# A change to a kernel

A Trainium2 kernel in raw Bass. Each change is traced through the code before it is run; then its result is given, and at the end why.

## The inputs

From the reference program:

~~~python
kernel_name = 'mk_flamingo_gated_d1_seqx_r4_2a2c68'
~~~

The reference program's inputs, by name, type and shape:

~~~text
x: float32 [4, 1024, 256]
ctx_1024: float32 [4, 77, 256]
g_xattn: float32 [1]
g_ffn: float32 [1]
L0_xattn_W_q: float32 [256, 256]
L0_xattn_b_q: float32 [256]
L0_xattn_W_k: float32 [256, 256]
L0_xattn_b_k: float32 [256]
L0_xattn_W_v: float32 [256, 256]
L0_xattn_b_v: float32 [256]
L0_xattn_W_o: float32 [256, 256]
L0_xattn_b_o: float32 [256]
L0_ffn_ln_g: float32 [256]
L0_ffn_ln_b: float32 [256]
L0_ffn_Wr: float32 [256, 7]
L0_ffn_W1: float32 [7, 256, 1024]
L0_ffn_W3: float32 [7, 256, 1024]
L0_ffn_W2: float32 [7, 1024, 256]
L0_ffn_W1s: float32 [256, 1024]
L0_ffn_W3s: float32 [256, 1024]
L0_ffn_W2s: float32 [1024, 256]
~~~

## The kernel

This version passes the check below. Parts that the changes do not touch are left out, as marked.

~~~python
from contextlib import ExitStack
import concourse.bass as bass
import concourse.mybir as mybir
F32 = mybir.dt.float32
F32R = mybir.dt.float32r
I32 = mybir.dt.int32
U32 = mybir.dt.uint32
ALU = mybir.AluOpType
ACT = mybir.ActivationFunctionType
AX = mybir.AxisListType
P = 128
B, S, D = 4, 1024, 256
SK = 77
H, DH = 16, 16
FF = 1024
E = 7
CAP = 732
EPS = 1e-5
T = B * S
N = 512
TT = N // P
NB = T // N
KD = D // P
NF = FF // P
NPAIR = H // 2
NG = 2
SLOT = 2 * DH
RT = 122
NR = CAP // RT
HALF = CAP // 2
NTT = T // P
NSL = E * NR
WCOLS = KD * FF
PIECE = 512
NPIECE = 3 * WCOLS // PIECE
# ... lines 36 to 46 stand in the diff
    def __init__(self, i, c):
        self.i, self.c = i, c
        self.n = i * 2 + c
    def at(self, n):
        return isinstance(self.n, int) and self.n == n
    def next(self):
        return Turn(self.i, 1) if self.c == 0 else Turn(self.i + 1, 0)
    def prev(self):
        return Turn(self.i, 0) if self.c == 1 else Turn(self.i - 1, 1)
def first_period(do, b):
# ... lines 57 to 68 left out
    do("transpose_x", n)
    do("maxima", b, 2)
# ... lines 71 to 76 stand in the diff
        do("scores", b, half)
    do("stack", n)
# ... lines 79 to 84 left out
    do("maxima_T", n)
    do("stack_maxima", n)
# ... lines 87 to 92 stand in the diff
    def nxt(step, *args):
        do(step, n, *args)
    def up(k):
        do("up", f, k)
# ... lines 97 to 109 stand in the diff
    up(2)
    do("project", b)
# ... lines 112 to 119 left out
    up(4)
    down(2)
    do("logits", b)
# ... lines 123 to 128 stand in the diff
    down(4)
    down(5)
    nxt("maxima", 3)
# ... lines 132 to 139 stand in the diff
    down(7)
    do("shared_out", f)
def last_period(do, b):
    f = b.prev()
    def up(n, e=f):
# ... lines 145 to 153 stand in the diff
    do("project", b)
# ... lines 155 to 161 left out
    up(5)
    do("logits", b)
# ... lines 164 to 193 stand in the diff
    def do(step, *args):
        if step in steps:
            steps[step](*args)
# ... lines 197 to 216 left out
    return p % 4 // 2
# ... lines 218 to 227 stand in the diff
    if b.at(1):
# ... lines 229 to 236 left out
class Steps:
    def __init__(self, eng, sem, base):
        self.eng, self.sem, self.base, self.k = eng, sem, base, 0
    def did(self, ins):
        self.k += 1
        ins.then_inc(self.sem, 1)
    def wait(self):
        self.eng.wait_ge(self.sem, self.base + self.k)
def build(nc, a, out):
# ... lines 246 to 248 left out
    def sb(name, shape, dt=F32):
        return ctx.enter_context(nc.sbuf_tensor(name, shape, dt))
    KB = 256
    AR = sb("split_operands", [P, 142 * KB], F32R)
    def ar(off_kb, *dims):
        n = 1
        for d in dims:
            n *= d
        v = AR[:, off_kb * KB:off_kb * KB + n]
        names = "abcd"[:len(dims)]
        if len(dims) == 1:
            return v
        return v.rearrange(f"p ({' '.join(names)}) -> p {' '.join(names)}", **dict(zip(names, dims)))
    W0 = ar(0, 2, 3, WCOLS)
    W1_ = ar(48, 2, 3, WCOLS)
# ... lines 264 to 269 left out
    hTs = [ar(130, 2, KD, N), ar(106, 2, KD, N)]
    gT = ar(114, 2, RING, N)
# ... lines 272 to 274 left out
    wrs = sb("router_split", [P, KD, 2 * E], F32R)
# ... lines 276 to 287 left out
    prob = [af(8, 2, N), af(12, 2, N), af(20, 2, N), sb("probabilities", [P, 2, N])]
# ... lines 289 to 297 left out
    stage = [af(0, WCOLS), af(8, WCOLS)]
    xg = [af(16, NR, D), af(22, NR, D)]
    ye = af(28, NR, D)
    rc = sb("recip_den", [P, N])
# ... lines 302 to 304 left out
    ctx_f = af(36, KD, B, SK)
# ... lines 306 to 313 stand in the diff
    bk = sb("bias_k", [P, KD])
    lng = sb("ln_gain", [P, KD])
    lnb = sb("ln_bias", [P, KD])
# ... lines 317 to 328 left out
    tabg = sb("gather_table", [P, NSL], I32)
    tabs = sb("scatter_table", [P, NSL], I32)
    tabw = sb("gate_table", [P, NSL])
    gidx = [sb("gather_now0", [P, NR], I32), sb("gather_now1", [P, NR], I32)]
    sidx = [sb("scatter_now0", [P, NR], I32), sb("scatter_now1", [P, NR], I32)]
    gw = [sb("gates_now0", [P, NR]), sb("gates_now1", [P, NR])]
# ... lines 335 to 371 stand in the diff
    stage_loaded = [sig["stage_loaded0"], sig["stage_loaded1"]]
    shared_loaded = [sig[f"shared_loaded{j}"] for j in range(3)]
    x_loaded = [sig["x_loaded0"], sig["x_loaded1"]]
    out_stored = [sig["out_stored0"], sig["out_stored1"]]
# ... lines 376 to 387 left out
    def matrix(e, m):
        buf = (e.c + m) % 2
        order = [(0, 0), (0, 2), (1, 1)] if buf == 0 else [(0, 1), (1, 0), (1, 2)]
        before = 16 if buf == 0 else 0
        return buf, (e.i * 3 + order.index((e.c, m)) + 1) * 16 + before
    def q_of(b):
        return hTs[0] if b.at(0) else qT
    def apart(eng):
        eng.sem_inc(sig["passed"], 1)
# ... lines 397 to 511 left out
    def _(pool):
        st = Steps(pool, sig["pool_const"], 0)
        def do(ins):
            st.did(ins)
            st.wait()
# ... lines 517 to 523 left out
        do(pool.affine_select(out=kneg, in_=kneg.bitcast(F32), compare_op=ALU.not_equal, fill=-1.0, base=0,
                              pattern=[[-1, H], [0, SK]], channel_multiplier=1))
# ... lines 526 to 528 left out
        do(pool.affine_select(out=lower[:, :], in_=mones[:, :], compare_op=ALU.is_gt, fill=0.0, base=0,
                              pattern=[[1, P]], channel_multiplier=-1))
# ... lines 531 to 573 left out
        def norm2(b):
            pool.wait_ge(sig["rstd2_ready"], b.n)
            pool.wait_ge(sig["mv2_ready"], b.n + 1)
            apart(pool)
            pool.tensor_scalar(vs[1][:, :], mv[1][:, :, 1], 1.0 + EPS, EPS * EPS, ALU.mult, ALU.add)\
# ... lines 579 to 615 stand in the diff
            for t in range(NR):
                pool.indirect_dma_start(xg[e.c][0:RT, t, :], None, zscr,
# ... lines 618 to 627 stand in the diff
            for half in range(2):
                if half == 1 and has_second_next(e):
                    pool.wait_ge(sig["xeT_ready"], (e.n + 1) * 2 * KD)
                    gather(e.next().next())
                pool.wait_ge(sig["acc_done"], T // P + (e.n * 2 + half + 1) * (NR // 2))
# ... lines 633 to 641 left out
    def _(act):
# ... lines 643 to 705 left out
        def attention_hi(b):
            act.wait_ge(sig["attn_done"], (b.n + 1) * NG)
            act.copy(q_of(b)[:, 0, 1], att[:, 1]).then_inc(sig["ah_ready"], 1)
        def transpose_z(b):
            for k in range(KD):
                act.wait_ge(sig["zT_ready"], b.n * KD + k + 1)
                act.activation(hTs[b.c][:, 0, k], bank[z_bank(b) + k][:, :], ACT.Identity, bias=lnb[:, k:k + 1],
# ... lines 713 to 719 stand in the diff
        def up(b, f):
            if f >= 1:
                hidden_hi(b, f - 1)
            act.wait_ge(sig["a_ready"], b.n * NF + f + 1)
            if f >= 2:
                act.wait_ge(sig["gmul_done"], b.n * NF + f - 1)
            act.activation(sil[f % 2], bank[2 * f % 3][:, :], ACT.Silu).then_inc(sig["sil_done"], 1)
        def last_hidden(b):
            hidden_hi(b, NF - 1)
        def split_piece(e, n):
# ... lines 730 to 734 left out
            act.copy(dst, stage[buf][:, j * PIECE:(j + 1) * PIECE]).then_inc(sig["wsplit_hi"], 1)
        def xe_hi(e, g):
            k, half = g % KD, g // KD
            ps = bank[XE_BANK[g] if e.at(0) else 7]
# ... lines 739 to 768 stand in the diff
            for n in range(2 * NF + 1):
                if n >= 1:
                    act.wait_ge(sig["gmul_done"], base + n)
                    act.copy(gT[:, 0, (n - 1) % RING, 0:HALF], gf[:, (n - 1) % 2, 0:HALF]).then_inc(sig["gh_ready"], 1)
                if n < 2 * NF:
                    act.wait_ge(sig["a_ready"], base + n + 1)
# ... lines 775 to 782 left out
    def _(dve):
# ... lines 784 to 822 left out
            st = Steps(dve, sig["dve_s1"], b.n * 7)
# ... lines 824 to 859 left out
            st = Steps(dve, sig["dve_s2"], b.n * 7)
# ... lines 861 to 877 left out
        def transpose_z(b):
            for k in range(KD):
                dve.wait_ge(sig["hl_ready"], b.n * KD + k)
                dve.wait_ge(sig["hh_ready"], b.n * KD + k + 1)
                dve.tensor_scalar(hf[:, :], bank[z_bank(b) + k][:, :], lng[:, k:k + 1], lnb[:, k:k + 1], ALU.mult, ALU.add)\
                   .then_inc(sig["hf_ready"], 1)
                dve.wait_ge(sig["hf_ready"], b.n * KD + k + 1)
                dve.tensor_tensor(hTs[b.c][:, 1, k], hf[:, :], hTs[b.c][:, 0, k].bitcast(F32), ALU.subtract)\
# ... lines 886 to 893 stand in the diff
               .then_inc(sig["gl_ready"], 1)
        def up(b, f):
            if f >= 1:
                hidden_lo(b, f - 1)
            dve.wait_ge(sig["b_ready"], b.n * NF + f + 1)
            dve.wait_ge(sig["sil_done"], b.n * NF + f + 1)
            if f >= 2:
# ... lines 901 to 906 stand in the diff
            for t in range(TT):
                dve.wait_ge(sig["acc_ready"], b.n * TT + t // 2 * 2 + 2)
# ... lines 909 to 992 stand in the diff
            ps = bank[XE_BANK[g] if e.at(0) else 7]
            dve.wait_ge(sig["xe_lo"], e.n * 4 + g)
            dve.wait_ge(sig["xe_hi"], e.n * 4 + g + 1)
            dve.tensor_scalar(hf[:, 0:HALF], ps[:, 0:HALF], lng[:, k:k + 1], lnb[:, k:k + 1], ALU.mult, ALU.add)\
               .then_inc(sig["xe_f"], 1)
# ... lines 998 to 1010 stand in the diff
            dve.tensor_copy(gw[e.c][0:RT, :], tabw[0:RT, bass.ds(e.n * NR, NR)]).then_inc(sig["gw_ready"], 1)
        def split_piece(e, n):
            m, j = n // 4, n % 4
            buf, _ = matrix(e, m)
            dve.wait_ge(sig["wsplit_hi"], e.n * NPIECE + 4 * NSTEP0 + n + 1)
            w = W1_ if e.c == 0 else W0
            cols = slice(j * PIECE, (j + 1) * PIECE)
            dve.tensor_tensor(w[:, 1, m, cols], stage[buf][:, cols], w[:, 0, m, cols].bitcast(F32), ALU.subtract)\
               .then_inc(sig["wsplit_lo"], 1)
        def y_out(e, half):
# ... lines 1021 to 1026 stand in the diff
                dve.tensor_scalar(ye[0:RT, r, :], bank[4 + t][0:RT, 0:D], gw[e.c][0:RT, r:r + 1], None, ALU.mult)\
                   .then_inc(sig["acc_done"], 1)
        def expert(e):
            base = NB * NF + e.n * 2 * NF
            dve.wait_ge(sig["acc_done"], T // P + e.n * NR)
# ... lines 1032 to 1035 left out
            for n in range(2 * NF + 1):
# ... lines 1037 to 1041 left out
                if n < 2 * NF:
# ... lines 1043 to 1045 left out
                    dve.tensor_tensor(gf[:, n % 2, 0:HALF], bank[2 * (n % 2) + 1][:, 0:HALF], sil[n % 2][:, 0:HALF],
                                      ALU.mult).then_inc(sig["gmul_done"], 1)
                if not e.at(E - 1) and n < NPIECE:
                    split_piece(e.next(), n)
                if not e.at(E - 1) and n in XT_AT:
                    xe_lo(e.next(), XT_AT.index(n))
# ... lines 1052 to 1059 stand in the diff
        def three(o, lhs, rhs, first, last):
            pe.matmul(o, lhs[0], rhs[0], start=first, stop=False)
# ... lines 1062 to 1135 left out
        def maxima_T(b):
            pe.wait_ge(sig["m_done"], (b.n + 1) * TT)
            for t in range(TT):
                mm = pe.transpose(bank[maxT_bank(b)][0:H, t * P:(t + 1) * P], mx[:, t], ident[:, :])
            mm.then_inc(sig["mT_ready"], 1)
        def pv(b, p):
            half = p // 4
            if p == 0:
                if b.at(0):
# ... lines 1145 to 1153 stand in the diff
            s = place_in_tile(p)
            for values in (True, False):
                for q in (p, p + 1):
                    for w in range(2):
                        at = column_tile(q, w)
                        mm = pe.matmul(bank[4 + 2 * half + (0 if values else 1)][at:at + SLOT, :],
# ... lines 1160 to 1177 left out
        def scores(b, half):
# ... lines 1179 to 1190 left out
            else:
# ... lines 1192 to 1199 stand in the diff
                    pe.wait_ge(sig["x1_ready"], b.n * TT + t - banks + 1)
                for k in range(KD):
                    mm = three(bank[project_bank(b, t)][:, 0:D], [q_of(b)[:, j, k, t * P:(t + 1) * P] for j in range(2)],
                               [wat[:, j, 3, k] for j in range(2)], k == 0, k == KD - 1)
                mm.then_inc(sig["oproj_ready"], 1)
        def transpose_z(b):
# ... lines 1206 to 1209 left out
            for k in range(KD):
                for t in range(TT):
                    if k == 0:
                        pe.wait_ge(sig["z_ready"], b.n * TT + t + 1)
                    mm = pe.transpose(bank[z_bank(b) + k][:, t * P:(t + 1) * P], zb[:, t, k * P:(k + 1) * P], ident[:, :])
                mm.then_inc(sig["zT_ready"], 1)
        def logits(b):
            if b.at(0):
                pe.wait_ge(sig["wr_ready"], 1)
# ... lines 1219 to 1232 stand in the diff
                pe.wait_ge(sig["wsplit_lo"], 4 * NSTEP0)
            for w, ready in ((0, sig["a_ready"]), (1, sig["b_ready"])):
                if w == 0 and f >= 2:
                    pe.wait_ge(sig["gmul_done"], b.n * NF + f - 1)
                if w == 1 and f >= 1:
                    pe.wait_ge(sig["sil_done"], b.n * NF + f)
                for k in range(KD):
                    mm = three(bank[(2 * f + w) % 3][:, :],
                               [W0[:, j, w, k * FF + f * P:k * FF + (f + 1) * P] for j in range(2)],
                               [hTs[b.c][:, j, k] for j in range(2)], k == 0, k == KD - 1)
                mm.then_inc(ready, 1)
        def down(b, f):
            pe.wait_ge(sig["gl_ready"], b.n * NF + f + 1)
            for t in range(TT):
# ... lines 1247 to 1250 left out
                pe.matmul(o, lhs[0], rhs[1], start=False, stop=False, skip_group_check=True)
# ... lines 1252 to 1283 stand in the diff
                          "logits_T": logits_T, "up": up, "down": down, "count": count, "place": place,
                          "first_tokens": first_tokens})
        def expert(e):
            base = NB * NF + e.n * 2 * NF
            w = W1_ if e.c == 0 else W0
            def down(n):
                half, f = n // NF, n % NF
# ... lines 1291 to 1344 left out
~~~

## The check

Each version is built for the chip and then run in the instruction-level simulator with its race detector on. The run must end, and the outputs must be finite and agree with the reference within bounds. A version can fail by a data race, a semaphore race, a deadlock, NaN or inf, wrong values, a read of memory that it has not written, or a refusal by the build. The simulator fills memory that was never written with NaN and refuses most reads of bytes that still belong to an earlier tile.

## Change 1, to the kernel above

~~~diff
--- before.py
+++ after.py
@@ -36,11 +36,13 @@
 RING = 4
 NCONST = 8
 NQST = 13
-XE_BANK = (1, 3, 4, 5)
+XE_BANK = (3, 4, 5, 4)
 XT_AT = (6, 8, 10, 12)
-OHB = 4
-OHV = 8
-TABLE_AT = 4
+NCHOOSE = 15
+NSLOTS = 10
+NASSIGN = 2 * TT
+NVAL = 3 * NSL
+POOL_PIECES = 8
 NSTEP0 = WCOLS // PIECE
 MAX_HEADS = ((0, 6), (6, 12), (12, 16))
 class Turn:
@@ -71,6 +73,7 @@
     do("maxima", b, 3)
     do("maxima_T", b)
     do("stack_maxima", b)
+    do("route_const")
     do("queries", n)
     do("first_scores", b)
     for half in range(2):
@@ -87,6 +90,9 @@
     do("norm2", b)
     do("transpose_z", b)
     do("first_scores", n)
+    do("logits", b)
+    do("logits_T", b)
+    do("choose", b)
     do("norm", n.next())
 def period(do, b):
     n, f = b.next(), b.prev()
@@ -97,13 +103,16 @@
     def down(k):
         do("down", f, k)
     nxt("keys")
+    if not b.at(1):
+        do("slots", f)
     do("scores", b, 0)
+    if b.at(1):
+        do("count", f)
+        do("counted", f)
+        do("slots", f)
     do("scores", b, 1)
-    if b.at(1):
-        do("logits", f)
     up(0)
-    if b.at(1):
-        do("logits_T", f)
+    do("place", f)
     do("attention_hi", b)
     up(1)
     nxt("transpose_x")
@@ -123,6 +132,7 @@
     up(5)
     do("logits_T", b)
     down(3)
+    do("choose", b)
     nxt("maxima", 1)
     up(6)
     nxt("maxima", 2)
@@ -132,8 +142,10 @@
     up(7)
     nxt("maxima_T")
     nxt("stack_maxima")
+    do("count", b)
     down(6)
     do("last_hidden", f)
+    do("counted", b)
     nxt("first_scores")
     if not b.at(NB - 2):
         do("norm", n.next())
@@ -145,9 +157,11 @@
         do("up", e, n)
     def down(n, e=f):
         do("down", e, n)
+    do("slots", f)
     do("scores", b, 0)
     do("scores", b, 1)
     up(0)
+    do("place", f)
     up(1)
     do("attention_hi", b)
     up(2)
@@ -164,30 +178,32 @@
     down(3)
     up(6)
     do("logits_T", b)
-    do("choose", 0)
+    do("choose", b)
+    do("first_pieces", 0)
     down(4)
     down(5)
     up(7)
+    do("count", b)
+    do("counted", b)
     down(6)
     do("last_hidden", f)
-    do("choose", 1)
+    do("slots", b)
+    do("first_pieces", 1)
     down(7)
     do("shared_out", f)
-    for k in range(NF):
+    up(0, b)
+    do("place", b)
+    do("table")
+    do("first_pieces", 2)
+    for k in range(1, NF):
         up(k, b)
-        if k == 0:
-            do("count")
-        if k == 1:
-            do("slots")
-        do("place", k, 0)
+        if k == NF - 1:
+            do("first_tokens", 0)
         if k >= 2:
             down(k - 2, b)
-        do("place", k, 1)
-        if k == TABLE_AT:
-            do("table")
     do("last_hidden", b)
-    do("first_tokens")
     down(NF - 2, b)
+    do("first_tokens", 1)
     down(NF - 1, b)
     do("shared_out", b)
 def token_blocks(eng, steps):
@@ -218,10 +234,10 @@
 def feature_at(h):
     p, w = h // 2, h % 2
     return h // 8 * P + column_tile(p, w) + place_in_tile(p) * DH
-def placed(k, part):
-    each = -(-2 * NTT // (2 * (TABLE_AT - 2)))
-    m = 2 * (k - 3) + part
-    return min(max(m, 0) * each, 2 * NTT), min(max(m + 1, 0) * each, 2 * NTT)
+def count_bank(b):
+    return 7 if b.at(0) else 4
+def place_bank(b):
+    return 5 if b.at(NB - 1) else 3
 def max_banks(b, t):
     if b.at(0):
         return (0, 1, 2) if t % 2 else (3, 4, 5)
@@ -306,8 +322,7 @@
     ident = sb("ident", [P, P])
     mones = sb("ones", [P, P])
     lower = sb("earlier_tokens", [P, P])
-    lgall = sb("logit_parts", [P, NTT, 2 * E])
-    lgs = sb("logits_T", [2 * E, N])
+    lgs = prob[3][0:2 * E, 0]
     tbo = af(19, D)
     bvb = af(39, D)[0:SK]
     bq = sb("bias_q", [P, KD])
@@ -335,37 +350,39 @@
     bank = [ctx.enter_context(nc.psum_tensor(f"bank{j}", [P, 512], F32)) for j in range(8)]
     kscr = nc.dram_tensor("k_scratch", (2, D, B * SK), F32).ap()
     zscr = nc.dram_tensor("z_scratch", (T, D), F32).ap()
-    at = {}
-    def rt(region_kb, *dims):
-        n = 1
-        for d in dims:
-            n *= d
-        off = at.get(region_kb, 0)
-        at[region_kb] = off + n
-        v = AF[:, region_kb * KB + off:region_kb * KB + off + n]
-        names = "abcd"[:len(dims)]
-        if len(dims) == 1:
-            return v
-        return v.rearrange(f"p ({' '.join(names)}) -> p {' '.join(names)}", **dict(zip(names, dims)))
-    r_lg, r_tmp, r_em8 = (rt(16, NTT, E) for _ in range(3))
-    r_oh = rt(16, 2, NTT, E)
-    r_tot, r_inc = (rt(16, 2 * NTT, E) for _ in range(2))
-    r_m, r_i, r_g = (rt(24, 2, NTT) for _ in range(3))
-    r_d, r_e2, r_tok = (rt(24, NTT) for _ in range(3))
-    r_pos, r_hi, r_lo, r_ge, r_ones = (rt(24, 2 * NTT) for _ in range(5))
-    r_iota = rt(24, P)
-    r_steps = rt(24, NR)
-    r_row = rc[:, 0:OHB * RT].rearrange("p (a b) -> p a b", a=OHB)
-    r_val = [rt(36, OHV, 2, NSL), rt(44, OHV, 2, NSL)]
-    assert at[16] <= 8 * KB and at[24] <= 4 * KB and at[36] <= 4 * KB
+    r_lg, r_tmp = sb("logits", [P, TT, E]), sb("route_tmp", [P, TT, E])
+    r_em8 = sb("expert_minus_8", [P, E])
+    r_oh = sb("one_hots", [P, 2, TT, E])
+    r_cum = [sb("counts_before0", [P, 2, TT, E]), sb("counts_before1", [P, 2, TT, E])]
+    r_m, r_i = sb("top_values", [P, 2, TT]), sb("top_experts", [P, 2, TT])
+    r_d, r_e2 = sb("top_difference", [P, TT]), sb("top_ratio", [P, TT])
+    r_g, r_gl = sb("gates", [P, 2, TT]), sb("gates_lo", [P, 2, TT])
+    r_gh = sb("gates_hi", [P, 2, TT], F32R)
+    r_tok = sb("token_numbers", [P, 2, TT])
+    r_inc = sb("positions_by_expert", [P, NASSIGN, E])
+    r_reach = sb("steps_reached", [P, NASSIGN, NR - 1])
+    r_pos, r_ge, r_hi, r_lo = (sb(f"slot_{n}", [P, NASSIGN]) for n in ("position", "steps", "column", "row"))
+    r_iota = sb("row_numbers", [P, P])
+    r_steps = sb("step_bounds", [P, NR - 1])
+    r_slot = sb("slot_numbers", [P, NR])
+    r_mask = sb("second_choices", [P, E, NR])
+    r_tab = sb("table_parts", [P, 2, 3, NSL])
+    def one_hot_rows(b):
+        return ar(96, NASSIGN, RT) if b.at(NB - 1) else \
+            gT[:, 0, 2:4].rearrange("p a n -> p (a n)")[:, 0:NASSIGN * RT].rearrange("p (n r) -> p n r", n=NASSIGN)
+    def one_hot_values(b):
+        return ar(100, 2, TT, 3, NSL) if b.at(NB - 1) else \
+            gT[:, 1, 2:4].rearrange("p a n -> p (a n)")[:, 0:NASSIGN * NVAL]\
+            .rearrange("p (c t k s) -> p c t k s", c=2, t=TT, k=3)
     names = """passed consts_loaded bk_loaded ctx_loaded wk_loaded wq_loaded wo_loaded stage_loaded0 stage_loaded1 shared_loaded0 shared_loaded1 shared_loaded2 x_loaded0 x_loaded1 ident_ready zeros_ready ones_ready pool_const
     tanh_done wsplit_hi wsplit_lo tbo_ready ctx_hi ctx_lo wr_hi wr_ready kps_ready k_hi k_lo k_stored vps_ready v_ready
     mv_ready rstd_pre rstd_ready xn_ready xb_ready xT_ready xh_ready xl_ready q_ready qh_ready ql_ready
     qst_loaded qst_rest_loaded kst_loaded kbd_loaded vst_ready m_ready m_done mT_ready mtr_ready
     scores_ready exp_done pv_done recip_done attn_done ah_ready al_ready oproj_ready x1_ready mv2_ready rstd2_pre rstd2_ready
-    z_ready z_stored zT_ready hh_ready hf_ready hl_ready lg_ready lgs_ready lgT_ready lg_done
+    z_ready z_stored zT_ready hh_ready hf_ready hl_ready lg_ready lgs_ready lgT_ready lg_low lg_done
     a_ready b_ready sil_done gmul_done gh_ready gl_ready acc_ready acc_done out_stored0 out_stored1
-    dve_s1 dve_s2 route_step r_onehots r_counts slots_ready rexp_done r_const tab_done oh_row oh_column oh_val oh_used
+    dve_s1 dve_s2 choose_step slot_step table_step r_onehots r_counts counts_read r_totals rexp_done gates_ready r_const
+    oh_row oh_column gate_parts oh_val placed place_added tok_next
     gather_idx gathered0 gathered1 scattered ye_free
     xeT_ready xe_hi xe_f xe_lo sidx_ready gw_ready""".split()
     sig = {n: sem(n) for n in names}
@@ -579,37 +596,49 @@
                 .then_inc(sig["rstd2_pre"], 1)
             pool.wait_ge(sig["rstd2_pre"], b.n + 1)
             pool.tensor_tensor(rstd[1][:, :], vs[1][:, :], nhalf[:, :], ALU.pow).then_inc(sig["rstd2_ready"], 1)
-        def route_const(ch):
-            if ch > 0:
-                return
-            pool.wait_ge(sig["lg_done"], NB)
-            pool.wait_ge(sig["z_stored"], 16 * NB)
-            pool.iota(r_em8, pattern=[[0, NTT], [1, E]], base=-8, channel_multiplier=0,
+        def route_const():
+            for c in range(2):
+                pool.memset(r_cum[c][:, :, :, :], 0.0).then_inc(sig["r_const"], 1)
+            pool.memset(r_tab[:, :, :, :], 0.0).then_inc(sig["r_const"], 1)
+            pool.iota(r_em8[:, :], pattern=[[1, E]], base=-8, channel_multiplier=0,
                       allow_small_or_imprecise_dtypes=True).then_inc(sig["r_const"], 1)
-            pool.iota(r_tok, pattern=[[P, NTT]], base=1, channel_multiplier=1,
+            pool.iota(r_tok[:, :, :], pattern=[[0, 2], [P, TT]], base=1, channel_multiplier=1,
                       allow_small_or_imprecise_dtypes=True).then_inc(sig["r_const"], 1)
-            pool.iota(r_iota, pattern=[[1, P]], base=0, channel_multiplier=0,
+            pool.iota(r_iota[:, :], pattern=[[1, P]], base=0, channel_multiplier=0,
                       allow_small_or_imprecise_dtypes=True).then_inc(sig["r_const"], 1)
-            pool.iota(r_steps, pattern=[[RT, NR]], base=RT, channel_multiplier=0,
+            pool.iota(r_steps[:, :], pattern=[[RT, NR - 1]], base=RT, channel_multiplier=0,
                       allow_small_or_imprecise_dtypes=True).then_inc(sig["r_const"], 1)
-            pool.memset(r_ones, 1.0).then_inc(sig["r_const"], 1)
-            for n in range(NPIECE):
+            pool.iota(r_slot[:, :], pattern=[[RT, NR]], base=0, channel_multiplier=1,
+                      allow_small_or_imprecise_dtypes=True).then_inc(sig["r_const"], 1)
+        def split_pieces(part):
+            for n in range(part * 4, min(part * 4 + 4, POOL_PIECES)):
                 m, j = n // 4, n % 4
                 cols = slice(j * PIECE, (j + 1) * PIECE)
                 pool.wait_ge(sig["wsplit_hi"], 4 * NSTEP0 + n + 1)
                 pool.tensor_tensor(W1_[:, 1, m, cols], stage[matrix(Turn(0, 0), m)[0]][:, cols],
                                    W1_[:, 0, m, cols].bitcast(F32), ALU.subtract).then_inc(sig["wsplit_lo"], 1)
-        def onehot_values():
-            pool.wait_ge(sig["slots_ready"], 1)
-            gall = r_g.rearrange("p c t -> p (c t)")
-            wide = lambda v: v.unsqueeze(2).broadcast_to([P, OHV, NSL])
-            for n in range(0, 2 * NTT, OHV):
-                v = r_val[n // OHV % 2]
-                pool.wait_ge(sig["oh_column"], n // OHV + 1)
-                pool.tensor_tensor(v[:, :, 0], v[:, :, 1], wide(r_tok[:, n % NTT:n % NTT + OHV]), ALU.mult)\
-                    .then_inc(sig["oh_val"], 1)
-                pool.wait_ge(sig["oh_val"], n // OHV * 2 + 1)
-                pool.tensor_tensor(v[:, :, 1], v[:, :, 1], wide(gall[:, n:n + OHV]), ALU.mult).then_inc(sig["oh_val"], 1)
+        def onehot_values(b):
+            wide = lambda v: v.unsqueeze(3).broadcast_to([P, 2, TT, NSL])
+            v = one_hot_values(b)
+            pool.wait_ge(sig["oh_column"], b.n + 1)
+            if b.at(0):
+                pool.wait_ge(sig["r_const"], 8)
+            pool.wait_ge(sig["tok_next"], b.n)
+            pool.tensor_tensor(v[:, :, :, 0], v[:, :, :, 2].bitcast(F32), wide(r_tok[:, :, :]), ALU.mult)\
+                .then_inc(sig["oh_val"], 1)
+            pool.wait_ge(sig["gates_ready"], b.n + 1)
+            apart(pool)
+            pool.tensor_scalar(r_gh[:, :, :], r_g[:, :, :], 1.0, None, ALU.mult).then_inc(sig["gate_parts"], 1)
+            pool.wait_ge(sig["gate_parts"], b.n * 2 + 1)
+            pool.tensor_tensor(r_gl[:, :, :], r_g[:, :, :], r_gh[:, :, :].bitcast(F32), ALU.subtract)\
+                .then_inc(sig["gate_parts"], 1)
+            pool.tensor_tensor(v[:, :, :, 1], v[:, :, :, 2].bitcast(F32), wide(r_gh[:, :, :].bitcast(F32)), ALU.mult)\
+                .then_inc(sig["oh_val"], 1)
+            pool.wait_ge(sig["gate_parts"], b.n * 2 + 2)
+            pool.wait_ge(sig["oh_val"], b.n * 3 + 2)
+            pool.tensor_tensor(v[:, :, :, 2], v[:, :, :, 2].bitcast(F32), wide(r_gl[:, :, :]), ALU.mult)\
+                .then_inc(sig["oh_val"], 1)
+            pool.tensor_scalar(r_tok[:, :, :], r_tok[:, :, :], float(N), None, ALU.add).then_inc(sig["tok_next"], 1)
         def gather(e):
             pool.wait_ge(sig["gather_idx"], e.n + 1)
             apart(pool)
@@ -618,10 +647,12 @@
                                         bass.IndirectOffsetOnAxis(ap=gidx[e.c][0:RT, t:t + 1].bitcast(U32), axis=0))\
                     .then_inc(gathered[e.c], 16)
         def first_gather():
+            pool.wait_ge(sig["z_stored"], 16 * NB)
             gather(Turn(0, 0))
             gather(Turn(0, 1))
         token_blocks(pool, {"norm": norm, "scores": attention_lo, "stack": stationary_values, "norm2": norm2,
-                            "choose": route_const, "slots": onehot_values, "table": first_gather})
+                            "route_const": route_const, "first_pieces": split_pieces, "slots": onehot_values,
+                            "table": first_gather})
         for c in range(2):
             pool.wait_ge(out_stored[c], 16 * NB // 2 + 16 * c)
         def expert(e):
@@ -713,7 +744,7 @@
                                scale=lng[:, k:k + 1]).then_inc(sig["hh_ready"], 1)
         def logits(b):
             act.wait_ge(sig["lg_ready"], b.n + 1)
-            act.copy(lgs[:, :], bank[3 if b.at(0) else 5][0:2 * E, :]).then_inc(sig["lgs_ready"], 1)
+            act.copy(lgs, bank[4 if b.at(0) else 5][0:2 * E, :]).then_inc(sig["lgs_ready"], 1)
         def hidden_hi(b, f):
             act.wait_ge(sig["gmul_done"], b.n * NF + f + 1)
             act.copy(gT[:, 0, f % RING], gf[:, f % 2]).then_inc(sig["gh_ready"], 1)
@@ -739,30 +770,25 @@
             act.wait_ge(sig["xeT_ready"], e.n * 4 + g + 1)
             act.activation(xe[e.c][:, 0, k, half * HALF:(half + 1) * HALF], ps[:, 0:HALF], ACT.Identity,
                            bias=lnb[:, k:k + 1], scale=lng[:, k:k + 1]).then_inc(sig["xe_hi"], 1)
-        def first_pieces(k):
-            for n in range(3 * k, 3 * k + 3):
+        def first_pieces(part):
+            for n in range(4 * part, 4 * part + 4):
                 split_piece(Turn(0, 0), n)
-        def choose(ch):
-            first_pieces(ch)
-        def count():
-            act.wait_ge(sig["r_onehots"], 1)
-            act.activation(r_e2, r_d, ACT.Exp).then_inc(sig["rexp_done"], 1)
-            first_pieces(2)
-        def place(k, part):
-            if k == 1 and part == 0:
-                first_pieces(3)
+        def gate_exps(b):
+            act.wait_ge(sig["r_onehots"], b.n + 1)
+            act.wait_ge(sig["gates_ready"], b.n)
+            act.activation(r_e2[:, :], r_d[:, :], ACT.Exp).then_inc(sig["rexp_done"], 1)
         def store_last(b):
             if b.at(NB - 1):
                 act.wait_ge(sig["acc_done"], NB * TT)
                 act.dma_start(out_rows[b.n], x1[b.c]).then_inc(out_stored[b.c], 16)
-        def first_tokens():
-            for g in range(4):
+        def first_tokens(half):
+            for g in range(2 * half, 2 * half + 2):
                 xe_hi(Turn(0, 0), g)
         token_blocks(act, {"project_keys": project_keys, "project_values": project_values,
                            "first_scores": first_scores, "scores": scores, "attention_hi": attention_hi,
                            "transpose_x": transpose_x, "queries": queries, "maxima_T": maxima_T,
                            "transpose_z": transpose_z, "logits": logits, "up": up, "last_hidden": last_hidden,
-                           "choose": choose, "count": count, "place": place,
+                           "slots": gate_exps, "first_pieces": first_pieces,
                            "first_tokens": first_tokens, "shared_out": store_last})
         def expert(e):
             base = NB * NF + e.n * 2 * NF
@@ -886,8 +912,11 @@
                    .then_inc(sig["hl_ready"], 1)
         def logits_T(b):
             dve.wait_ge(sig["lgT_ready"], b.n + 1)
-            dve.tensor_copy(lgall[:, bass.ds(b.n * TT, TT), :],
-                            bank[3][:, 0:64].rearrange("p (t e) -> p t e", t=TT)[:, :, 0:2 * E]).then_inc(sig["lg_done"], 1)
+            dve.wait_ge(sig["r_onehots"], b.n)
+            parts = bank[5 if b.at(0) else 3][:, 0:64].rearrange("p (t e) -> p t e", t=TT)
+            dve.tensor_copy(r_tmp[:, :, :], parts[:, :, E:2 * E]).then_inc(sig["lg_low"], 1)
+            dve.wait_ge(sig["lg_low"], b.n + 1)
+            dve.tensor_tensor(r_lg[:, :, :], parts[:, :, 0:E], r_tmp[:, :, :], ALU.add).then_inc(sig["lg_done"], 1)
         def hidden_lo(b, f):
             dve.wait_ge(sig["gh_ready"], b.n * NF + f + 1)
             dve.tensor_tensor(gT[:, 1, f % RING], gf[:, f % 2], gT[:, 0, f % RING].bitcast(F32), ALU.subtract)\
@@ -901,6 +930,7 @@
                 dve.wait_ge(sig["gl_ready"], b.n * NF + f - 1)
             dve.tensor_tensor(gf[:, f % 2], bank[(2 * f + 1) % 3][:, :], sil[f % 2], ALU.mult)\
                .then_inc(sig["gmul_done"], 1)
+            last_pieces(b, f)
         def last_hidden(b):
             hidden_lo(b, NF - 1)
         def shared_out(b):
@@ -909,84 +939,92 @@
                 dve.scalar_tensor_tensor(out=x1[b.c][:, t], in0=bank[6 + t // 2][:, t % 2 * D:t % 2 * D + D],
                                          scalar=tgf[:, 0:1], in1=x1[b.c][:, t], op0=ALU.mult, op1=ALU.add)\
                    .then_inc(sig["acc_done"], 1)
-        rst = Steps(dve, sig["route_step"], 0)
-        def do(ins):
-            rst.did(ins)
-            rst.wait()
-        def choose(ch):
+        def choose(b):
+            st = Steps(dve, sig["choose_step"], b.n * NCHOOSE)
+            def do(ins):
+                st.did(ins)
+                st.wait()
             fl = lambda v: v.rearrange("p t e -> p (t e)")
-            bc = lambda v: v.unsqueeze(2).broadcast_to([P, NTT, E])
-            if ch == 0:
-                dve.wait_ge(sig["lg_done"], NB)
-                dve.wait_ge(sig["r_const"], 5)
-                do(dve.tensor_tensor(r_lg, lgall[:, :, 0:E], lgall[:, :, E:2 * E], ALU.add))
-            else:
-                do(dve.scalar_tensor_tensor(out=fl(r_lg), in0=fl(r_oh[:, 0]), scalar=-3e38, in1=fl(r_lg),
+            bc = lambda v: v.unsqueeze(2).broadcast_to([P, TT, E])
+            em8 = r_em8[:, :].unsqueeze(1).broadcast_to([P, TT, E])
+            if b.at(0):
+                dve.wait_ge(sig["r_const"], 8)
+            dve.wait_ge(sig["lg_done"], b.n + 1)
+            dve.wait_ge(sig["r_counts"], b.n)
+            dve.wait_ge(sig["rexp_done"], b.n)
+            for c in range(2):
+                if c == 1:
+                    do(dve.scalar_tensor_tensor(out=fl(r_lg[:, :, :]), in0=fl(r_oh[:, 0]), scalar=-3e38,
+                                                in1=fl(r_lg[:, :, :]), op0=ALU.mult, op1=ALU.add))
+                do(dve.tensor_reduce(r_m[:, c], r_lg[:, :, :], AX.X, ALU.max))
+                do(dve.tensor_tensor(r_tmp[:, :, :], r_lg[:, :, :], bc(r_m[:, c]), ALU.is_equal))
+                do(dve.tensor_tensor(r_tmp[:, :, :], r_tmp[:, :, :], em8, ALU.mult))
+                do(dve.tensor_reduce(r_i[:, c], r_tmp[:, :, :], AX.X, ALU.min))
+                do(dve.tensor_tensor(r_oh[:, c], em8, bc(r_i[:, c]), ALU.is_equal))
+            st.did(dve.tensor_tensor(r_d[:, :], r_m[:, 1], r_m[:, 0], ALU.subtract))
+            now, after = r_cum[b.c], r_cum[1 - b.c]
+            for t in range(TT - 1):
+                do(dve.tensor_tensor(now[:, :, t + 1], now[:, :, t], r_oh[:, :, t], ALU.add))
+            assert st.k == NCHOOSE
+            dve.tensor_tensor(after[:, :, 0], now[:, :, TT - 1], r_oh[:, :, TT - 1], ALU.add).then_inc(sig["r_onehots"], 1)
+        def counted(b):
+            dve.wait_ge(sig["r_counts"], b.n + 1)
+            dve.tensor_tensor(r_inc[:, :, :], bank[count_bank(b)][:, 0:NASSIGN * E].rearrange("p (n e) -> p n e", e=E),
+                              r_oh.rearrange("p c t e -> p (c t) e"), ALU.mult).then_inc(sig["counts_read"], 1)
+        def slots(b):
+            st = Steps(dve, sig["slot_step"], b.n * NSLOTS)
+            def do(ins):
+                st.did(ins)
+                st.wait()
+            cols, rows = one_hot_values(b), one_hot_rows(b)
+            wide = lambda v, n: v.unsqueeze(2).broadcast_to([P, NASSIGN, n])
+            each = lambda v, n: v.unsqueeze(1).broadcast_to([P, NASSIGN, n])
+            dve.wait_ge(sig["counts_read"], b.n + 1)
+            do(dve.tensor_reduce(r_pos[:, :], r_inc[:, :, :], AX.X, ALU.add))
+            do(dve.tensor_scalar(r_pos[:, TT:], r_pos[:, TT:], -1.0, float(CAP - 1), ALU.mult, ALU.add))
+            do(dve.tensor_tensor(r_reach[:, :, :], wide(r_pos[:, :], NR - 1), each(r_steps[:, :], NR - 1), ALU.is_ge))
+            do(dve.tensor_reduce(r_ge[:, :], r_reach[:, :, :], AX.X, ALU.add))
+            do(dve.scalar_tensor_tensor(out=r_hi[:, :], in0=r_i.rearrange("p c t -> p (c t)"), scalar=float(NR),
+                                        in1=r_ge[:, :], op0=ALU.mult, op1=ALU.add))
+            do(dve.tensor_scalar(r_hi[:, :], r_hi[:, :], 8.0 * NR, None, ALU.add))
+            st.did(dve.scalar_tensor_tensor(out=r_lo[:, :], in0=r_ge[:, :], scalar=-float(RT), in1=r_pos[:, :],
                                             op0=ALU.mult, op1=ALU.add))
-            do(dve.tensor_reduce(r_m[:, ch], r_lg, AX.X, ALU.max))
-            do(dve.tensor_tensor(r_tmp, r_lg, bc(r_m[:, ch]), ALU.is_equal))
-            do(dve.tensor_tensor(r_tmp, r_tmp, r_em8, ALU.mult))
-            do(dve.tensor_reduce(r_i[:, ch], r_tmp, AX.X, ALU.min))
-            do(dve.tensor_tensor(r_oh[:, ch], r_em8, bc(r_i[:, ch]), ALU.is_equal))
-            if ch == 1:
-                dve.tensor_tensor(r_d, r_m[:, 1], r_m[:, 0], ALU.subtract).then_inc(sig["r_onehots"], 1)
-        def count():
-            dve.wait_ge(sig["rexp_done"], 1)
-            do(dve.tensor_scalar(r_d, r_e2, 1.0, None, ALU.add))
-            do(dve.reciprocal(r_g[:, 0], r_d))
+            dve.tensor_tensor(cols[:, :, :, 2].rearrange("p c t s -> p (c t) s"), each(r_iota[:, 0:NSL], NSL),
+                              wide(r_hi[:, :], NSL), ALU.is_equal).then_inc(sig["oh_column"], 1)
+            dve.wait_ge(sig["rexp_done"], b.n + 1)
+            dve.wait_ge(sig["gate_parts"], b.n * 2)
+            dve.wait_ge(sig["oh_val"], b.n * 3)
+            do(dve.tensor_scalar(r_g[:, 1], r_e2[:, :], 1.0, None, ALU.add))
+            do(dve.reciprocal(r_g[:, 0], r_g[:, 1]))
             do(dve.tensor_scalar(r_g[:, 0], r_g[:, 0], tgf[:, 0:1], None, ALU.mult))
-            do(dve.tensor_tensor(r_g[:, 1], r_g[:, 0], r_e2, ALU.mult))
-            dve.wait_ge(sig["r_counts"], 2)
-            do(dve.tensor_copy(r_tot, bank[4][:, 0:2 * NTT * E].rearrange("p (t e) -> p t e", e=E)))
-            for e in range(E):
-                rst.did(dve.tensor_tensor_scan(r_inc[:, :, e], r_ones, r_tot[:, :, e], 0.0, ALU.mult, ALU.add))
-            rst.wait()
-            do(dve.tensor_tensor(r_inc, r_inc, r_tot, ALU.subtract))
-            do(dve.tensor_tensor(r_inc, bank[3][:, 0:2 * NTT * E].rearrange("p (t e) -> p t e", e=E), r_inc, ALU.add))
-            do(dve.tensor_tensor(r_inc, r_inc, r_oh.rearrange("p c t e -> p (c t) e"), ALU.mult))
-            do(dve.tensor_reduce(r_pos, r_inc, AX.X, ALU.add))
-        def onehot_columns(m):
-            n = m * OHV
-            if n >= 2 * OHV:
-                dve.wait_ge(sig["oh_used"], n - OHV)
-            dve.tensor_tensor(r_val[m % 2][:, :, 1], r_iota[:, 0:NSL].unsqueeze(1).broadcast_to([P, OHV, NSL]),
-                              r_hi[:, n:n + OHV].unsqueeze(2).broadcast_to([P, OHV, NSL]), ALU.is_equal)\
-               .then_inc(sig["oh_column"], 1)
-        def slots():
-            reached = r_inc.rearrange("p t e -> p (t e)")[:, 0:2 * NTT * NR].rearrange("p (t k) -> p t k", k=NR)
-            do(dve.tensor_tensor(reached, r_pos.unsqueeze(2).broadcast_to([P, 2 * NTT, NR]),
-                                 r_steps.unsqueeze(1).broadcast_to([P, 2 * NTT, NR]), ALU.is_ge))
-            do(dve.tensor_reduce(r_ge, reached, AX.X, ALU.add))
-            do(dve.tensor_scalar(r_hi, r_i.rearrange("p c t -> p (c t)"), float(NR), 8.0 * NR, ALU.mult, ALU.add))
-            do(dve.tensor_tensor(r_hi, r_hi, r_ge, ALU.add))
-            do(dve.scalar_tensor_tensor(out=r_lo, in0=r_ge, scalar=-float(RT), in1=r_pos, op0=ALU.mult, op1=ALU.add))
-            do(dve.tensor_scalar(r_ge, r_pos, float(CAP), None, ALU.is_ge))
-            last = dve.scalar_tensor_tensor(out=r_lo, in0=r_ge, scalar=1e6, in1=r_lo, op0=ALU.mult, op1=ALU.add)
-            last.then_inc(sig["slots_ready"], 1)
-            dve.wait_ge(sig["slots_ready"], 1)
-            onehot_columns(0)
-            onehot_columns(1)
-        def onehot_rows(first, last):
-            for n in range(first, last):
-                if n >= OHV and n % OHV == OHB and n + OHB < 2 * NTT:
-                    onehot_columns(n // OHV + 1)
-                if n >= OHB:
-                    dve.wait_ge(sig["oh_used"], n - OHB + 1)
-                dve.tensor_scalar(r_row[:, n % OHB], r_iota[:, 0:RT], r_lo[:, n:n + 1], None, ALU.is_equal)\
-                   .then_inc(sig["oh_row"], 1)
-        def place(k, part):
-            onehot_rows(*placed(k, part))
+            dve.tensor_tensor(r_g[:, 1], r_g[:, 0], r_e2[:, :], ALU.mult).then_inc(sig["gates_ready"], 1)
+            assert st.k == NSLOTS
+            dve.tensor_tensor(rows, each(r_iota[:, 0:RT], RT), wide(r_lo[:, :], RT), ALU.is_equal)\
+               .then_inc(sig["oh_row"], 1)
+        def place(b):
+            dve.wait_ge(sig["placed"], b.n + 1)
+            dve.wait_ge(sig["place_added"], b.n)
+            tab = r_tab[0:RT].rearrange("p c k s -> p (c k s)")
+            dve.tensor_tensor(tab, bank[place_bank(b)][0:RT, 0:2 * NVAL], tab, ALU.add).then_inc(sig["place_added"], 1)
         def table():
-            dve.wait_ge(sig["oh_used"], 2 * NTT)
-            tk = r_val[0][:, 0, 0]
-            do(dve.tensor_copy(tabw[0:RT, :], bank[5][0:RT, NSL:2 * NSL]))
-            do(dve.tensor_scalar(tk[0:RT], bank[5][0:RT, 0:NSL], -1.0, None, ALU.add))
-            do(dve.tensor_scalar(tabg[0:RT, :], tk[0:RT], 0.0, None, ALU.max))
-            do(dve.tensor_scalar(r_val[0][0:RT, 0, 1], tk[0:RT], 0.0, 2.0 * T, ALU.is_lt, ALU.mult))
-            dve.tensor_tensor(tabs[0:RT, :], tk[0:RT], r_val[0][0:RT, 0, 1], ALU.add).then_inc(sig["tab_done"], 1)
-            dve.wait_ge(sig["tab_done"], 1)
+            st = Steps(dve, sig["table_step"], 0)
+            def do(ins):
+                st.did(ins)
+                st.wait()
+            dve.wait_ge(sig["r_totals"], 1)
+            do(dve.tensor_tensor(r_mask[0:RT], r_slot[0:RT].unsqueeze(1).broadcast_to([RT, E, NR]),
+                                 bank[3][0:RT, 0:E].unsqueeze(2).broadcast_to([RT, E, NR]), ALU.is_ge))
+            dve.wait_ge(sig["place_added"], NB)
+            second = r_mask[0:RT].rearrange("p e r -> p (e r)").unsqueeze(1).broadcast_to([RT, 3, NSL])
+            do(dve.tensor_tensor(r_tab[0:RT, 1], r_tab[0:RT, 1], second, ALU.mult))
+            do(dve.tensor_tensor(r_tab[0:RT, 0], r_tab[0:RT, 0], r_tab[0:RT, 1], ALU.add))
+            do(dve.tensor_scalar(r_tab[0:RT, 1, 0], r_tab[0:RT, 0, 0], -1.0, None, ALU.add))
+            do(dve.tensor_scalar(tabg[0:RT, :], r_tab[0:RT, 1, 0], 0.0, None, ALU.max))
             for c in range(2):
                 dve.tensor_copy(gidx[c][0:RT, :], tabg[0:RT, c * NR:(c + 1) * NR]).then_inc(sig["gather_idx"], 1)
+            do(dve.tensor_tensor(tabw[0:RT, :], r_tab[0:RT, 0, 1], r_tab[0:RT, 0, 2], ALU.add))
+            do(dve.tensor_scalar(r_tab[0:RT, 1, 1], r_tab[0:RT, 1, 0], 0.0, 2.0 * T, ALU.is_lt, ALU.mult))
+            do(dve.tensor_tensor(tabs[0:RT, :], r_tab[0:RT, 1, 0], r_tab[0:RT, 1, 1], ALU.add))
         def xe_lo(e, g):
             k, half = g % KD, g // KD
             cols = slice(half * HALF, (half + 1) * HALF)
@@ -998,13 +1036,22 @@
             dve.wait_ge(sig["xe_f"], e.n * 4 + g + 1)
             dve.tensor_tensor(xe[e.c][:, 1, k, cols], hf[:, 0:HALF], xe[e.c][:, 0, k, cols].bitcast(F32), ALU.subtract)\
                .then_inc(sig["xe_lo"], 1)
-        def first_tokens():
-            for g in range(4):
+        def first_tokens(half):
+            for g in range(2 * half, 2 * half + 2):
                 xe_lo(Turn(0, 0), g)
+        def last_pieces(b, f):
+            if b.at(NB - 1) and 1 <= f <= NPIECE - POOL_PIECES:
+                n = POOL_PIECES + f - 1
+                m, j = n // 4, n % 4
+                cols = slice(j * PIECE, (j + 1) * PIECE)
+                dve.wait_ge(sig["wsplit_lo"], 4 * NSTEP0 + n)
+                dve.wait_ge(sig["wsplit_hi"], 4 * NSTEP0 + n + 1)
+                dve.tensor_tensor(W1_[:, 1, m, cols], stage[matrix(Turn(0, 0), m)[0]][:, cols],
+                                  W1_[:, 0, m, cols].bitcast(F32), ALU.subtract).then_inc(sig["wsplit_lo"], 1)
         token_blocks(dve, {"project_keys": project_keys, "keys_lo": keys_lo, "project_values": project_values, "norm": norm, "scores": scores, "transpose_x": transpose_x, "project": project,
                            "queries": queries, "norm2": norm2, "transpose_z": transpose_z, "logits_T": logits_T,
                            "maxima": maxima, "up": up, "last_hidden": last_hidden, "shared_out": shared_out,
-                           "choose": choose, "count": count,
+                           "choose": choose, "counted": counted,
                            "slots": slots, "place": place, "table": table, "first_tokens": first_tokens})
         def index_now(e):
             dve.tensor_copy(sidx[e.c][0:RT, :], tabs[0:RT, bass.ds(e.n * NR, NR)]).then_inc(sig["sidx_ready"], 1)
@@ -1021,6 +1068,8 @@
             if half == 0:
                 dve.wait_ge(sig["gw_ready"], e.n + 1)
                 dve.wait_ge(sig["ye_free"], e.n + 1)
+                for c in range(2):
+                    dve.wait_ge(out_stored[c], 16 * NB // 2 + 16 * c)
             for t in range(NR // 2):
                 dve.wait_ge(sig["acc_ready"], T // P + (e.n * 2 + half) * (NR // 2) + t + 1)
                 r = half * (NR // 2) + t
@@ -1052,8 +1101,6 @@
                 if n == NF + 1:
                     y_out(e, 0)
             y_out(e, 1)
-        for c in range(2):
-            dve.wait_ge(out_stored[c], 16 * NB // 2 + 16 * c)
         with_experts(dve, expert)
     @block.tensor
     def _(pe):
@@ -1145,9 +1192,14 @@
                     pe.wait_ge(sig["ones_ready"], 1)
                     pe.wait_ge(sig["ql_ready"], 2 * KD)
                 pe.wait_ge(sig["vst_ready"], (b.i + 1) * 4)
+                if b.at(1):
+                    pe.wait_ge(sig["lg_done"], 1)
+                elif not b.at(0):
+                    pe.wait_ge(sig["counts_read"], b.n)
             if p == 4:
                 if b.at(1):
                     pe.wait_ge(sig["hl_ready"], KD)
+                    pe.wait_ge(sig["counts_read"], 1)
                 elif not b.at(0):
                     pe.wait_ge(sig["acc_done"], (b.n - 1) * TT)
             pe.wait_ge(sig["exp_done"], b.n * NPAIR + p + 2)
@@ -1192,8 +1244,7 @@
                 pv(b, NPAIR - 2)
         def project(b):
             pe.wait_ge(sig["al_ready"], (b.n + 1) * KD)
-            if b.at(1):
-                pe.wait_ge(sig["lg_done"], 1)
+            pe.wait_ge(sig["place_added"], b.n)
             for t in range(TT):
                 banks = 2 if b.at(0) else 3
                 if t >= banks:
@@ -1219,14 +1270,15 @@
             pe.wait_ge(sig["hl_ready"], (b.n + 1) * KD)
             for k in range(KD):
                 for j in range(2):
-                    mm = pe.matmul(bank[3 if b.at(0) else 5][0:2 * E, :], wrs[:, k, :], hTs[b.c][:, j, k], start=(k + j == 0),
+                    mm = pe.matmul(bank[4 if b.at(0) else 5][0:2 * E, :], wrs[:, k, :], hTs[b.c][:, j, k], start=(k + j == 0),
                                    stop=(k + j == 2))
             mm.then_inc(sig["lg_ready"], 1)
         def logits_T(b):
             pe.wait_ge(sig["lgs_ready"], b.n + 1)
             apart(pe)
             for t in range(TT):
-                mm = pe.transpose(bank[3][:, 16 * t:16 * t + 2 * E], lgs[:, t * P:(t + 1) * P], ident[0:2 * E, 0:2 * E])
+                mm = pe.transpose(bank[5 if b.at(0) else 3][:, 16 * t:16 * t + 2 * E], lgs[:, t * P:(t + 1) * P],
+                                  ident[0:2 * E, 0:2 * E])
             mm.then_inc(sig["lgT_ready"], 1)
         def up(b, f):
             if b.at(0) and f == 0:
@@ -1252,32 +1304,40 @@
                 mm = pe.matmul(o, lhs[1], rhs[0], start=False, stop=(f == NF - 1), skip_group_check=True)
                 if f == NF - 1:
                     mm.then_inc(sig["acc_ready"], 1)
-        def count():
-            pe.wait_ge(sig["r_onehots"], 1)
-            oh = r_oh.rearrange("p c t e -> p (c t e)")
-            pe.matmul(bank[3][:, 0:2 * NTT * E], lower[:, :], oh, start=True, stop=True).then_inc(sig["r_counts"], 1)
-            pe.matmul(bank[4][:, 0:2 * NTT * E], mones[:, :], oh, start=True, stop=True).then_inc(sig["r_counts"], 1)
-        def place(k, part):
-            for n in range(*placed(k, part)):
-                pe.wait_ge(sig["oh_row"], n + 1)
-                pe.wait_ge(sig["oh_val"], 2 * (n // OHV + 1))
-                mm = pe.matmul(bank[5][0:RT, 0:2 * NSL], r_row[:, n % OHB],
-                               r_val[n // OHV % 2][:, n % OHV].rearrange("p a b -> p (a b)"),
-                               start=(n == 0), stop=(n == 2 * NTT - 1))
-                mm.then_inc(sig["oh_used"], 1)
+        def count(b):
+            pe.wait_ge(sig["r_onehots"], b.n + 1)
+            o = bank[count_bank(b)][:, 0:NASSIGN * E]
+            pe.matmul(o, lower[:, :], r_oh.rearrange("p c t e -> p (c t e)"), start=True, stop=False)
+            pe.matmul(o, mones[:, :], r_cum[b.c].rearrange("p c t e -> p (c t e)"), start=False, stop=True)\
+              .then_inc(sig["r_counts"], 1)
+            if b.at(NB - 1):
+                pe.matmul(bank[3][:, 0:E], mones[:, :], r_cum[1 - b.c][:, 0, 0], start=True, stop=True)\
+                  .then_inc(sig["r_totals"], 1)
+        def place(b):
+            pe.wait_ge(sig["oh_row"], b.n + 1)
+            pe.wait_ge(sig["oh_val"], 3 * (b.n + 1))
+            rows, vals = one_hot_rows(b), one_hot_values(b)
+            for c in range(2):
+                for t in range(TT):
+                    mm = pe.matmul(bank[place_bank(b)][0:RT, c * NVAL:(c + 1) * NVAL], rows[:, c * TT + t],
+                                   vals[:, c, t].rearrange("p k s -> p (k s)"), start=(t == 0), stop=(t == TT - 1))
+            mm.then_inc(sig["placed"], 1)
         def xpose(e, g):
             k, half = g % KD, g // KD
             pe.wait_ge(gathered[e.c], (e.i + 1) * NR * 16)
             if not e.at(0):
                 pe.wait_ge(sig["xe_lo"], e.n * 4 + g)
+            elif g == 0:
+                pe.wait_ge(sig["place_added"], NB)
+            elif g == 3:
+                pe.wait_ge(sig["xe_lo"], 2)
             ps = bank[XE_BANK[g] if e.at(0) else 7]
             for t in range(NR // 2):
                 mm = pe.transpose(ps[:, t * RT:(t + 1) * RT], xg[e.c][0:RT, half * (NR // 2) + t, k * P:(k + 1) * P],
                                   ident[0:RT, 0:RT])
             mm.then_inc(sig["xeT_ready"], 1)
-        def first_tokens():
-            pe.wait_ge(sig["gmul_done"], NB * NF - 1)
-            for g in range(4):
+        def first_tokens(half):
+            for g in range(2 * half, 2 * half + 2):
                 xpose(Turn(0, 0), g)
         token_blocks(pe, {"project_keys": project_keys, "project_values": project_values, "transpose_x": transpose_x, "queries": queries, "maxima": maxima, "maxima_T": maxima_T,
                           "first_scores": first_scores, "scores": scores, "project": project, "transpose_z": transpose_z, "logits": logits,
~~~

### Trace

**Step 1. Inventory, in order.**
- Constants: XE_BANK becomes (3,4,5,4); NCHOOSE 15, NSLOTS 10, NASSIGN 8, NVAL 126, POOL_PIECES 8.
- Schedules: routing goes per block (logits, choose, count, counted, slots, place); table and first_tokens move.
- `count_bank` is 7 or 4; `place_bank` is 5 or 3.
- `lgs` now lies in prob[3]; lgall is gone.
- Routing tensors get their own SBUF; one-hots live in gT slots 2,3 or at ar(96)/ar(100).
- Pool: route_const, split_pieces, onehot_values, first_gather.
- ACT: logits, first_pieces, gate_exps, first_tokens.
- DVE: logits_T, choose, counted, slots, place, table, last_pieces; the out_stored waits go into y_out.
- PE: pv, project, logits, logits_T, count, place, xpose waits.

**Step 2. Shapes and space.** NSL = 42. Rows take 8·122 = 976 words and values 8·126 = 1008, each within the 1024 of two gT slots. At ar(96) rows end below 100 KB, and values (4032 B) end below 104 KB. Place outputs 252 columns and count 56, each within one bank. New tensors total about 3.4 KB, while lgall (1792) and lgs (2048) free 3840 B. Padding adds little, so space barely moves.

**Step 3. Step counters.** choose: five steps at c=0, six at c=1, r_d, three cumulations = 15. slots: six, r_lo, three gate steps = 10. Bases b.n·15 and b.n·10 match. r_const has increments 2+1+5 = 8, equal to the waits for 8.

**Step 4. Is the arithmetic still the reference's?** `lower` times the one-hots plus `mones` times r_cum gives an exclusive position. Second choices become 731 − pos. An overflowing first choice at pos ≥ 732 has ge = 5 and lo ≥ 122, matching no row. A negative second position has ge = 0 and lo < 0, matching none. `r_slot >= totals` drops second choices that collide with first choices, so first choices keep priority. Column hi = (e−8)·6 + ge + 48 = 6e + ge. Empty slots give tk = −1, tabs = 8191, as before. Slot order inside an expert changes, but gate and token travel together.

**Step 5. Precision of place.** Operands are now F32R. Gates go as hi and lo and are added in table. Tokens go unsplit, up to 4096; 4095 needs 12 significant bits. The Trainium skill does not say how many bits fp32r keeps. The kernel's three-product splitting is consistent with about 12, which suffices; this stays a residual risk.

**Step 6. Do one-hots in gT clash with the ring?** Before: DVE shared_out of the preceding block waits for all acc_ready, set by the last down matmuls, and matmuls complete in order. slots(f) follows it on DVE. After: ACT's hidden_hi(f,2) waits gmul_done f.n·8+3, and DVE issues gmul 2 and later only after `dve.wait_ge(sig["placed"], b.n + 1)`. Both sides are ordered.

**Step 7. Pool chain at b=0, 3, 7.** v0 follows oh_column b+1. v1 follows r_gh by gate_parts 2b+1. v2 waits gate_parts 2b+2 and oh_val 3b+2, so v0 and v1 have read v[…,2]. r_tok is advanced after that wait, and the next block waits tok_next. Could r_gl be overwritten while the previous v2 reads it? The next gates_ready comes after DVE's `wait_ge(sig["oh_val"], b.n * 3)`, which covers v2.

**Step 8. DVE reuse.** r_oh and both r_cum are rewritten after r_counts b.n. r_d waits rexp_done b.n; r_e2 on ACT waits gates_ready b.n. r_hi and r_lo readers finish before placed, on which DVE has already waited. r_tmp in logits_T waits r_onehots b.n, and lg_low separates the copy from the add. Each DVE instruction reads at most one PSUM tensor, including r_mask.

**Step 9. lgs in prob[3].** ACT writes it after lg_ready, which PE signals after all of this block's pv. Does the next exp into prob[3] overtake logits_T? Its scores come from PE after logits_T in issue order, and matmuls complete in order. first_scores(n) precedes logits only for block 0; its body is left out, and pv's `exp_done ... p + 2` with p = 0 points to pairs 0 and 1 only.

**Step 10. Banks 3, 4, 5, 7.** Block 0: logits in 4, transposes in 5; pv(1) at p=0 waits lg_done 1. Count(0) in bank 7 follows PE's hl_ready wait, and pv at p=4 waits counts_read 1. Does that wait deadlock? Only if pv(1,4) belongs to scores half 0; the loop is partly left out, but final `pv(b, NPAIR - 2)` and a two-pair lead put pair 4 in half 1, after count. Later blocks: count in bank 4, pv p=0 waits counts_read b.n. Place in bank 3 comes after pv has waited for all exps, and project waits place_added b.n. Maxima banks of later blocks are not printed.

**Step 11. Accumulation groups.** Count starts once and then adds over the same 56 columns. Place closes c=0 before c=1 starts; `first_mm` clears bits, not data, as the Trainium skill's PSUM page states, so finished c=0 sums survive.

**Step 12. Bank 3 at the end.** xpose g=0 waits place_added 8, yet table reads totals from bank 3 after that increment. Is this a race? xpose also waits for gathered, whose gathers wait gather_idx, incremented after `do(r_mask…)` completed. That closes it. g=1 (bank 4) follows counts_read; g=2 (bank 5) follows place's read. g=3 reuses bank 4 after xe_lo 2, whose chain includes both readers of g=1. up stays in banks 0–2 and down in 6,7, so removing the gmul_done wait exposes nothing.

**Step 13. Early gathers.** xg is 16–28 KB. The old routing used 16–28 KB from choose(0) on, so it was free already. z_stored 128 is now waited in first_gather. xe_hi for g=0,1 now runs before last_hidden; where xe lies is left out, so overlap with gT cannot be excluded here.

**Step 14. Pieces.** ACT splits 4+4+4 = 12. Pool does 0–7, bringing wsplit_lo to 24. DVE at f=1 waits 24 and hi 25, and at f=4 waits 27 and 28. ACT part 2 precedes its up(1), so no cycle appears. Pool no longer waits lg_done, but wsplit_hi follows ACT's lg_ready wait, behind every PE attention read.

**Step 15. out_stored.** y_out waits before the first write to ye at half 0. Other DVE expert writes go to gT, gf, hf, xe, W and index tables, all apart from x1 as far as printed.

**Step 16. Weighing.** No printed line yields a fault. The riskiest access is the one-hots inside the gT ring, closed by the `placed` wait ahead of up(1). What remains is the unseen bank and xe layout and fp32r token precision. The forecast is a pass.

Verdict before the run: it passes the check (chance of passing: 77 in 100).

### Result

The version passed the check. It also gave the right result on a Trainium2 chip.

## Why change 1 passed

A near version failed with a data race:

~~~text
PsumBankConflict: PSUM bank conflict (core 0): DVE READ(bank4) and the earlier PE WRITE(bank4) both use PSUM bank 4, partitions 0-31, and nothing orders them: the earlier instruction is PE instruction #2453 and engine DVE is only synchronized with PE instructions through #2452.
Prior Instruction I-7396 :  PE Matmult out=[dt.float32@bank4_set+64:[[512, 128], [1, 7]]] in=[dt.float32@counts_before0_set:[[56, 128], [1, 7]], dt.float32@ones_set:[[128, 128], [1, 128]]] start_tensor_calc=True stop_tensor_calc=True tile_size=(128, 128) tile_position=(0, 0)  update:S[r_totals]++1
[cut]
~~~

From that version to this one:

~~~diff
--- before.py
+++ after.py
@@ -37,5 +37,5 @@
 NCONST = 8
 NQST = 13
-XE_BANK = (3, 4, 5, 3)
+XE_BANK = (3, 4, 5, 4)
 XT_AT = (6, 8, 10, 12)
 NCHOOSE = 15
@@ -1014,5 +1014,5 @@
             dve.wait_ge(sig["r_totals"], 1)
             do(dve.tensor_tensor(r_mask[0:RT], r_slot[0:RT].unsqueeze(1).broadcast_to([RT, E, NR]),
-                                 bank[4][0:RT, 64:64 + E].unsqueeze(2).broadcast_to([RT, E, NR]), ALU.is_ge))
+                                 bank[3][0:RT, 0:E].unsqueeze(2).broadcast_to([RT, E, NR]), ALU.is_ge))
             dve.wait_ge(sig["place_added"], NB)
             second = r_mask[0:RT].rearrange("p e r -> p (e r)").unsqueeze(1).broadcast_to([RT, 3, NSL])
@@ -1312,5 +1312,5 @@
               .then_inc(sig["r_counts"], 1)
             if b.at(NB - 1):
-                pe.matmul(bank[4][:, 64:64 + E], mones[:, :], r_cum[1 - b.c][:, 0, 0], start=True, stop=True)\
+                pe.matmul(bank[3][:, 0:E], mones[:, :], r_cum[1 - b.c][:, 0, 0], start=True, stop=True)\
                   .then_inc(sig["r_totals"], 1)
         def place(b):
@@ -1331,5 +1331,5 @@
                 pe.wait_ge(sig["place_added"], NB)
             elif g == 3:
-                pe.wait_ge(sig["xe_lo"], 1)
+                pe.wait_ge(sig["xe_lo"], 2)
             ps = bank[XE_BANK[g] if e.at(0) else 7]
             for t in range(NR // 2):
~~~

The easiest place to break is the extra matmul in `count(b)` for the last block. The matmul before it increments `r_counts`. DVE's `counted` waits only for `r_counts` at `b.n + 1`, then reads `bank[count_bank(b)]`, which is bank 4 there. PE may be running the totals matmul at that moment.

Here that matmul writes `bank[3][:, 0:E]`, so the two engines use different banks. Its reader, `table`, waits for `r_totals`. The DVE reads of bank 3 in `logits_T` end before `lg_done`, which leads through `choose` to `r_onehots`, and PE waits for that before `count`.

The near version wrote `bank[4][:, 64:64 + E]`. Its message names that write: `bank4_set+64`, `[1, 7]`, `S[r_totals]++1`. DVE was synchronized through PE instruction #2452, likely the `r_counts` matmul, and the totals matmul is #2453. The DVE reader's own line is cut; it is likely `counted`. Columns 0 to 55 and 64 to 70 are disjoint, but the Trainium skill's PSUM page states the deciding rule: two engines on one bank and quadrant at once collide even at disjoint columns. The message agrees. The near version on a chip was not run.

The trace in hindsight. Step 12 came nearest: it tests `table` and `xpose` on bank 3. No step asks whether `counted` reads the bank that the totals matmul, issued after `r_counts`, is writing. Step 10 puts count in bank 4 but omits totals, and the older `logits_T` read of bank 3 is not followed. The pass was therefore forecast without closing the central risk. Step 2 (other users of the 96 to 104 KB region, where the last block's one-hots lie), step 9 (users of `prob[3]`), step 10 (pair 4 of `pv`, maxima banks) and step 13 (place of `xe`) rest on left-out lines; step 5 assumes fp32r precision. The run settles these doubts for this kernel and these inputs: token precision sufficed, and no overlap or deadlock appeared.

To carry over. When a second matmul is issued after the one whose semaphore releases a reader on another engine, and nothing orders it with that reader, check that it writes a different PSUM bank or quadrant from the one being read; disjoint columns of the same bank and quadrant do not help.
